# A change to a kernel

A Trainium2 kernel in raw Bass. Each change is traced through the code before it is run; then its result is given, and at the end why.

## The inputs

From the reference program:

~~~python
kernel_name = 'mk_vit_tower_d2_tok_img512_r4_66d335'
~~~

The reference program's inputs, by name, type and shape:

~~~text
x: float32 [8, 32, 32, 29]
L0_tok_W: float32 [29, 128]
L0_attn_Wq: float32 [128, 128]
L0_attn_bq: float32 [128]
L0_attn_Wk: float32 [128, 128]
L0_attn_bk: float32 [128]
L0_attn_Wv: float32 [128, 128]
L0_attn_bv: float32 [128]
L0_attn_Wo: float32 [128, 128]
L0_attn_bo: float32 [128]
L0_attn_gamma: float32 [128]
L0_attn_beta: float32 [128]
L0_ffn_attn_w: float32 [128, 1]
L0_ffn_attn_b: float32 [1]
L0_ffn_gate_w: float32 [128, 8]
L0_ffn_gate_b: float32 [8]
L0_ffn_w1: float32 [8, 128, 512]
L0_ffn_b1: float32 [8, 512]
L0_ffn_w2: float32 [8, 512, 128]
L0_ffn_b2: float32 [8, 128]
L1_attn_W_qkv: float32 [128, 384]
L1_attn_b_qkv: float32 [384]
L1_attn_W_proj: float32 [128, 128]
L1_attn_b_proj: float32 [128]
L1_ffn_Wr: float32 [128, 8]
L1_ffn_W1: float32 [8, 128, 512]
L1_ffn_b1: float32 [8, 512]
L1_ffn_W2: float32 [8, 512, 128]
L1_ffn_b2: float32 [8, 128]
~~~

## The kernel

This version passes the check below. Parts that the changes do not touch are left out, as marked.

~~~python
from contextlib import ExitStack
import concourse.bass as bass
from concourse import mybir
F32 = mybir.dt.float32
F32R = mybir.dt.float32r
BF16 = mybir.dt.bfloat16
I32 = mybir.dt.int32
U32 = mybir.dt.uint32
ALU = mybir.AluOpType
ACT = mybir.ActivationFunctionType
AX = mybir.AxisListType.X
P = 128
EPS = 1e-5
CH = 512
TPC = CH // P
ROW = P + 2
LIMIT = 60.0
class Tally:
    def __init__(self, start, parity=0):
        self.start, self.count, self.parity = start, 0, parity
    def next(self):
        self.count += 1
        return self.start + self.count
    def buffer(self):
        return (self.parity + self.count + 1) % 2
    def ends(self, count):
        assert self.count == count, (self.count, count)
# ... lines 28 to 30 left out
    def sb(self, name, shape, dt=F32):
        return self.ctx.enter_context(self.nc.sbuf_tensor(f"{self.tag}_{name}", shape, dt))
    def ps(self, name, shape):
        return self.ctx.enter_context(self.nc.psum_tensor(f"{self.tag}_{name}", shape, F32))
    def sem(self, name):
        return self.ctx.enter_context(self.nc.semaphore(f"{self.tag}_{name}"))
def split_f32r(nc, eng, hi, lo, src):
    nc.vector.tensor_copy(hi, src)
    eng.drain()
    return nc.vector.tensor_tensor(lo, src, hi.bitcast(F32), ALU.subtract)
def product(nc, out, w_hi, w_lo, x_hi, x_lo, first=True, last=True):
    nc.tensor.matmul(out, w_lo, x_hi, start=first, stop=False)
    nc.tensor.matmul(out, w_hi, x_lo, start=False, stop=False)
    return nc.tensor.matmul(out, w_hi, x_hi, start=False, stop=last)
def normalise(nc, dve, src, dst, stat, mv, veps, rs, var_done, rs_done, n, tiles=TPC):
    for i in range(tiles):
        nc.vector.bn_stats(stat[:, i, :], src(i))
    dve.drain()
    for i in range(tiles):
        nc.vector.bn_aggr(mv[:, i, :], stat[:, i, :])
    dve.drain()
    nc.vector.tensor_scalar(veps[:, :], mv[:, :, 1], EPS, None, ALU.add).then_inc(var_done, 1)
    dve.wait_ge(rs_done, n)
    for i in range(tiles):
        last = nc.vector.tensor_scalar(dst(i), src(i), mv[:, i, 0:1], rs[:, i:i + 1], ALU.subtract, ALU.mult)
    return last
def moments(nc, dve, src, stat, mv, veps, var_done, tiles=TPC):
    for i in range(tiles):
        nc.vector.bn_stats(stat[:, i, :], src(i))
    dve.drain()
    for i in range(tiles):
        nc.vector.bn_aggr(mv[:, i, :], stat[:, i, :])
    dve.drain()
    nc.vector.tensor_scalar(veps[:, :], mv[:, :, 1], EPS, None, ALU.add).then_inc(var_done, 1)
def standardise(nc, src, dst, mv, rs, tiles=TPC):
    for i in range(tiles):
        last = nc.vector.tensor_scalar(dst(i), src(i), mv[:, i, 0:1], rs[:, i:i + 1], ALU.subtract, ALU.mult)
    return last
def embed_and_attend(nc, H, ident, half, mean1, rstd1, score1, ins, B, S, D, NH):
    DH = D // NH
    T = S // P
    KT = NH
    F = ins["xT"].shape[0]
    CPB = S // CH
# ... lines 75 to 99 left out
    with ExitStack() as ctx:
# ... lines 101 to 111 left out
        bcol = c.sb("bcol", [D, 2])
        brow = c.sb("brow", [P, 5, D])
        nT = [c.sb(f"nT{ch}", [D, CH]) for ch in range(CPB)]
        nT_hi, nT_lo = ([c.sb(f"{n}{ch}", [D, CH], F32R) for ch in range(CPB)] for n in ("nT_hi", "nT_lo"))
        qf = [[c.sb(f"{n}f{ch}", [D, CH]) for ch in range(CPB)] for n in "qk"]
        sq = [[c.sb(f"{n}sq{ch}", [D, CH], BF16) for ch in range(CPB)] for n in "qk"]
# ... lines 118 to 134 left out
        dk = [nc.dram_tensor(f"kparts{p}", [D, 2, 2, HALF], F32).ap() for p in range(2)]
        psS = [c.ps(f"psS{p}", [P, 2, CH]) for p in range(NSC)]
        psO, psA = c.ps("psO", [P, CH]), c.ps("psA", [P, CH])
# ... lines 138 to 149 left out
        def rounds(batch):
            for b in range(B):
                batch(b, b % 2, b > 0, b + 1 < B)
# ... lines 153 to 333 left out
            def scores(b, par, u):
                if u >= UNITS:
                    b, par, u = b + 1, 1 - par, u - UNITS
                if u == 0:
                    pe.wait_ge(stack_in, (b + 1) * STACK)
                    pe.wait_ge(guard_in, (b + 1) * GUARD)
                hp, rest = divmod(u, UPP)
                a, kt = divmod(rest, KT)
                for p in range(2):
                    last = nc.tensor.matmul(psS[score_buffer(u)][:, p, :], ks[par][64 * p:64 * p + KG, kt, hp * P:(hp + 1) * P],
                                            queries(par, hp, p, a), start=True, stop=True)
                last.then_inc(qk_done, 1)
# ... lines 346 to 356 left out
            def turn(pair):
                pe.wait_ge(o_evac, pair + 2)
                for i in range(4):
                    last = nc.tensor.transpose(psA[:, i * P:(i + 1) * P], o_sb[:, i * P:(i + 1) * P], ident[:, :])
                last.then_inc(ht_ps, 1)
# ... lines 362 to 366 left out
            def project(pair):
                pe.wait_ge(ctxT_done, pair + 1)
                for p in range(2):
                    last = nc.tensor.matmul(psA[:, p * P:(p + 1) * P], ctxT[:, p, :], w_raw[:, 3, :], start=True, stop=True)
                last.then_inc(op_done, 1)
# ... lines 372 to 612 left out
def rank(nc, dve, out, more, same, p, lower):
    shape = list(more.shape)
    mine, theirs = p.unsqueeze(3).broadcast_to(shape), p.unsqueeze(2).broadcast_to(shape)
    nc.vector.tensor_tensor(more, theirs, mine, ALU.is_gt)
    nc.vector.tensor_tensor(same, theirs, mine, ALU.is_equal)
    dve.drain()
    nc.vector.tensor_tensor(same, same, lower.unsqueeze(1).broadcast_to(shape), ALU.mult)
    dve.drain()
    nc.vector.tensor_tensor(more, more, same, ALU.add)
    dve.drain()
    return nc.vector.tensor_reduce(out, more, AX, ALU.add)
class Items:
    def __init__(self, R, rounds, per_x, per_w):
        self.R, self.rounds, self.per_x, self.per_w = R, rounds, per_x, per_w
# ... lines 627 to 645 left out
def expert_items(nc, c, block, items, ident, rows, raw1, raw2, rawb1, rawb2, out_func, rows_wait, rows_next, weigh,
                 raw1_in, raw2_in, w1_done, w2_done, x_ps, t_ps, NB, D):
    HID = NB * P
    R = items.R
    x_hi, x_lo = ([c.sb(f"{n}{i}", [D, CH], F32R) for i in range(2)] for n in ("x_hi", "x_lo"))
# ... lines 651 to 658 left out
    psX = c.ps("psX", [P, CH])
    psT = c.ps("psT", [P, CH])
    hi_done, x_done, h_ps, g_done, lo_done, y_ps, y_done, t_read = (c.sem(n) for n in "hi_done x_done h_ps g_done lo_done y_ps y_done t_read".split())
# ... lines 662 to 665 left out
        def hidden(it, k, then=None):
# ... lines 667 to 677 left out
        def first_bits(it, k):
            j = items.x_of(it, k)
            act.wait_ge(x_ps, j + 1)
            nc.scalar.activation(x_hi[xb(it, k)][:, :], psX[:, :], ACT.Copy).then_inc(hi_done, 1)
# ... lines 682 to 751 left out
        def split_x(it, k):
            j, b = items.x_of(it, k), xb(it, k)
            dve.wait_ge(hi_done, j + 1)
            nc.vector.tensor_tensor(x_lo[b][:, :], psX[:, :], x_hi[b][:, :].bitcast(F32), ALU.subtract).then_inc(x_done, 1)
# ... lines 756 to 798 left out
    E = ins["w1"].shape[0]
    T = S // P
    NT = B * T
    K = 2
# ... lines 803 to 805 left out
        attn_b, ones = c.sb("attn_b", [P, 1]), c.sb("ones", [P, P])
# ... lines 807 to 813 left out
        lg, pr = c.sb("lg", [B, E]), c.sb("pr", [B, 1, E])
        nmx, sm, rsm = c.sb("nmx", [B, 1]), c.sb("sm", [B, 1]), c.sb("rsm", [B, 1])
        beats, ties, rk = c.sb("beats", [B, 1, E, E]), c.sb("ties", [B, 1, E, E]), c.sb("rk", [B, 1, E])
        lower = c.sb("lower", [P, E, E])
        places = c.sb("places", [P, 2, K, E])
        sel, val = c.sb("sel", [B, K, E]), c.sb("val", [B, K, E])
# ... lines 820 to 822 left out
        psX, psT = c.ps("psX", [P, CH]), c.ps("psT", [P, CH])
        tab_in, mx_done, pool_done, exp_done, gate_out, gate_in, pe_gate, dve_gate = (c.sem(n) for n in (
            "tab_in mx_done pool_done exp_done gate_out gate_in pe_gate dve_gate").split())
# ... lines 826 to 920 left out
def sequence_experts(nc, H, ident, mean1, rstd1, gate, chosen, ins, B, S, D):
    E, _, HID = ins["w1"].shape
    NB = HID // P
    T = S // P
    CPB = S // CH
    K = 2
    assert NB == 4 and CPB == 2
    with ExitStack() as ctx:
# ... lines 929 to 934 left out
        step, f_done, x_ps, t_ps, w1_done, w2_done = (c.sem(n) for n in "step f_done x_ps t_ps w1_done w2_done".split())
# ... lines 936 to 939 left out
        def _(sp):
            def load(b, r, which):
                e = sp.value_load(chosen[0:1, bass.ds(b * K + r, 1)], min_val=0, max_val=E - 1)
                if which == 1:
                    sp.dma_start(raw1[r][:, :], ins["w1"][bass.ds(e, 1), :, :].rearrange("o d h -> d (o h)")).then_inc(raw1_in[r], 16)
                    sp.dma_start(rawb1[r][:, :], ins["b1"][bass.ds(e, 1), :, :].rearrange("o p n -> p (o n)")).then_inc(raw1_in[r], 16)
                else:
                    sp.dma_start(raw2[r][:, :, :], ins["w2"][bass.ds(e, 1), :, :].rearrange("o (n p) d -> p (o n) d", p=P)).then_inc(raw2_in[r], 16)
                    sp.dma_start(rawb2[r][:, :], ins["b2"][bass.ds(e, 1), :].rearrange("o p -> p o")).then_inc(raw2_in[r], 16)
# ... lines 949 to 951 left out
            with sp.Fori(0, B - 1) as b:
                for r in range(K):
                    for which, done in ((1, w1_done), (2, w2_done)):
                        sp.wait_ge(done, b * K + (r + 1))
                        sp.sem_inc(step, 1)
                        load(b + 1, r, which)
        def rows_wait(pe, it, k):
            pe.wait_ge(f_done, items.x_of(it, k) + 1)
        def rows_next(dve, it, k, does):
            if items.new_x((k + 3) % items.R) and does(3):
                b, k = items.at(it, k, 3)
                j, ch = items.x_of(b, k), k // K
                if not (isinstance(j, int) and j == 0):
                    dve.wait_ge(x_ps, j)
# ... lines 966 to 969 left out
                last.then_inc(f_done, 1)
        def weigh(dve, psT, b, k):
            ch, r = divmod(k, K)
            dve.wait_ge(t_ps, b * items.R + (k + 3))
            out = H[:, bass.ds(b * T + ch * TPC, TPC), :]
            return nc.vector.scalar_tensor_tensor(out, psT[:, :].rearrange("p (i d) -> p i d", d=D), gate[:, bass.ds(b, 1), r], out,
                                                  ALU.mult, ALU.add)
        expert_items(nc, c, block, items, ident, lambda it, k: f, raw1, raw2, rawb1, rawb2, ACT.Gelu, rows_wait, rows_next, weigh,
# ... lines 978 to 984 stand in the diff
    T = S // P
    G = SB // SG
    E = ins["Wr"].shape[1]
# ... lines 988 to 993 stand in the diff
        f, xT = [c.sb(f"f{p}", [P, T, D]) for p in range(2)], c.sb("xT", [D, S])
        x_hi, x_lo = c.sb("x_hi", [D, S], F32R), c.sb("x_lo", [D, S], F32R)
        w_qk, w_v, w_proj, w_r = c.sb("w_qk", [D, 2, D]), c.sb("w_v", [D, D]), c.sb("w_proj", [D, D]), c.sb("w_r", [D, E])
# ... lines 997 to 1003 stand in the diff
        qk = [c.sb(n, [D, S]) for n in ("q", "k")]
        v = c.sb("v", [P, G, D])
        mx, sm = c.sb("mx", [P, G]), c.sb("sm", [P, G])
# ... lines 1007 to 1162 stand in the diff
                        last = nc.tensor.matmul(psS[a * SB:(a + 1) * SB, g * SB:(g + 1) * SB], place(qk[0], g * SG + a), place(qk[1], g * SG + a),
                                                start=True, stop=True)
                last.then_inc(s_ps, 1)
            def attend(b):
# ... lines 1167 to 1173 stand in the diff
                    last.then_inc(o_ps, 1)
# ... lines 1175 to 1253 stand in the diff
                nc.vector.reciprocal(sm[:, :], sm[:, :])
# ... lines 1255 to 1340 stand in the diff
    M = B * S // CH
    with ExitStack() as ctx:
        c = Core(nc, ctx, "g1")
        ones = c.sb("ones", [P, P])
        n_f, n_i = c.sb("n_f", [1, 1, E]), c.sb("n_i", [1, E], I32)
        mark, upto = c.sb("mark", [1, E, M]), c.sb("upto", [1, E, E])
        tiles, ends = c.sb("tiles", [1, 1, E]), c.sb("ends", [1, 1, E])
# ... lines 1348 to 1353 left out
        tab_in, ready, n_ps, counted, done, padded = (c.sem(n) for n in "tab_in ready n_ps counted done padded".split())
        with nc.Block() as block:
            @block.sync
            def _(sp):
                for dst, n in ((upto[:, :, :], "upto"), (steps[:, :, :], "steps"), (number[:, :], "number"), (pad_place[:, :, :], "pad_place")):
                    sp.dma_start(dst, ins[n]).then_inc(tab_in, 16)
                sp.wait_ge(done, 1)
                for e in range(E + 1):
                    first = e * STRIDE if e == E else e * STRIDE + sp.value_load(n_i[0:1, e:e + 1], min_val=0, max_val=B * S)
                    sp.dma_start(queue[bass.ds(first, CH), :].rearrange("(p i) c -> p i c", p=P), pad[:, :, :]).then_inc(padded, 16)
                sp.wait_ge(padded, 16 * (E + 1))
# ... lines 1365 to 1371 stand in the diff
                pe.wait_ge(ready, 1)
                nc.tensor.matmul(ps[:, 0:E], ones[:, :], counts[:, :], start=True, stop=True).then_inc(n_ps, 1)
            @block.vector
            def _(dve):
                nc.vector.memset(ones[:, :], 1.0).then_inc(ready, 1)
                nc.vector.memset(pad[:, :, :], 0.0)
                dve.drain()
                dve.wait_ge(tab_in, 16 * 4)
# ... lines 1380 to 1413 left out
def token_experts(nc, queue, result, tile_e, tile_row, ident, ins, B, S, D):
    E, _, HID = ins["W1"].shape
    NB = HID // P
    N = tile_e.shape[1]
    assert NB == 4 and N % 4 == 0
    with ExitStack() as ctx:
# ... lines 1420 to 1424 left out
        rows = [c.sb(f"rows{i}", [P, TPC, ROW]) for i in range(2)]
        meta = [c.sb(f"meta{i}", [P, TPC, 2]) for i in range(4)]
        idx = [c.sb(f"idx{i}", [P, TPC], U32) for i in range(2)]
        out = [c.sb(f"out{i}", [P, TPC, D]) for i in range(2)]
        step, x_ps, t_ps, w1_done, w2_done, meta_done, out_ready, waited = (c.sem(n) for n in "step x_ps t_ps w1_done w2_done meta_done out_ready waited".split())
        raw1_in, raw2_in, rows_in, sent = ([c.sem(f"{n}{i}") for i in range(2)] for n in ("raw1_in", "raw2_in", "rows_in", "sent"))
# ... lines 1431 to 1479 left out
        def weigh(dve, psT, it, k):
# ... lines 1481 to 1485 left out
            last = nc.vector.tensor_tensor(out[k % 2][:, :, :], psT[:, :].rearrange("p (i d) -> p i d", d=D),
# ... lines 1487 to 1492 left out
def add_results(nc, H, result, out, B, S, D):
    T = S // P
    with ExitStack() as ctx:
# ... lines 1496 to 1498 left out
        both, summed, stored = c.sem("both"), c.sem("summed"), c.sem("stored")
        with nc.Block() as block:
            def load(eng, k):
                for b in range(B):
                    rows = result[k * B * S + b * S:k * B * S + (b + 1) * S, :]
                    eng.dma_start(y[b][k][:, :, :], rows.rearrange("(t p) d -> p t d", p=P)).then_inc(y_in[b], 16)
            @block.sync
            def _(sp):
# ... lines 1507 to 1512 left out
            def _(act):
                load(act, 1)
            @block.gpsimd
            def _(pool):
# ... lines 1517 to 1520 left out
            def _(dve):
                for b in range(B):
                    dve.wait_ge(both, b + 1)
                    h = H[:, b * T:(b + 1) * T, :]
                    nc.vector.tensor_tensor(h, h, y[b][0][:, :, :], ALU.add).then_inc(summed, 1)
def tower(nc, ins, out):
    B, S, D, NH = 8, 1024, 128, 8
    nc.disable_value_cache = True
    with ExitStack() as ctx:
        c = Core(nc, ctx, "all")
        H = c.sb("H", [P, B * S // P, D])
        ident = c.sb("ident", [P, P])
        half = c.sb("half", [P, 8])
        mean1, rstd1, score1 = (c.sb(n, [P, B * S // P]) for n in ("mean1", "rstd1", "score1"))
        ld = c.sem("ld")
        with nc.Block() as block:
            @block.sync
            def _(sp):
                sp.dma_start(ident[:, :], ins["ident"]).then_inc(ld, 16)
                sp.wait_ge(ld, 16)
            @block.vector
            def _(dve):
                nc.vector.memset(half[:, :], -0.5)
        embed_and_attend(nc, H, ident, half, mean1, rstd1, score1, ins, B, S, D, NH)
        gate, chosen = c.sb("gate", [P, B, 2]), c.sb("chosen", [1, B * 2], I32)
        sequence_gates(nc, H, mean1, rstd1, score1, gate, chosen, ins, B, S, D)
        sequence_experts(nc, H, ident, mean1, rstd1, gate, chosen, ins, B, S, D)
        E = ins["Wr"].shape[1]
        K = 2
        counts = c.sb("counts", [P, E])
        tiles = -(-(K * B * S // CH + E - 1) // 4) * 4
# ... lines 1552 to 1559 stand in the diff
        token_experts(nc, queue, result, tile_e, tile_row, ident, ins, B, S, D)
        add_results(nc, H, result, out, B, S, D)
def host(inputs):
    import math
    import numpy as np
    g = {k: np.asarray(v) for k, v in inputs.items()}
    b, h, w, f = g["x"].shape
    S, D = h * w, g["L0_tok_W"].shape[1]
    pos = np.arange(2 * S, dtype=np.float32)[:, None]
# ... lines 1569 to 1577 left out
    E, B = 8, b
# ... lines 1579 to 1590 left out
    CH, K = 512, 2
    M, N = b * S // CH, -(-(K * b * S // CH + 7) // 4) * 4
    a["before"] = np.triu(np.ones((128, 128), np.float32), 1)
    a["base"] = np.tile((np.arange(8) * (b * S + CH)).astype(np.float32), (128, 1, 1))
    a["place_of"] = (np.arange(128)[:, None, None] + np.arange(K)[:, None] * b * S + np.arange(b * S // 128) * 128).astype(np.int32)
    a["upto"] = np.tril(np.ones((8, 8), np.float32))[None]
    a["steps"] = (np.arange(M) * CH).astype(np.float32)[None, None]
    a["number"] = np.arange(N).astype(np.float32)[None]
    a["pad_place"] = np.tile((K * b * S + np.arange(128)).astype(np.int32)[:, None, None], (1, 4, 1))
# ... lines 1600 to 1605 stand in the diff
def kernel(**inputs):
    import numpy as np
    import concourse.bacc as bacc
    from concourse.bass_utils import run_bass_kernel_spmd
    arrays = host(inputs)
    shape = inputs["x"].shape
    S, D = shape[1] * shape[2], inputs["L0_tok_W"].shape[1]
    nc = bacc.Bacc("TRN2", target_bir_lowering=False, num_devices=1)
    ins = {n: nc.dram_tensor(n, a.shape, mybir.dt.from_np(a.dtype), kind="ExternalInput").ap() for n, a in arrays.items()}
# ... lines 1615 to 1618 left out
~~~

## The check

Each version is built for the chip and then run in the instruction-level simulator with its race detector on. The run must end, and the outputs must be finite and agree with the reference within bounds. A version can fail by a data race, a semaphore race, a deadlock, NaN or inf, wrong values, a read of memory that it has not written, or a refusal by the build. The simulator fills memory that was never written with NaN and refuses most reads of bytes that still belong to an earlier tile. The race detector takes semaphore waits and drains, with what follows from them, as order. Queue order serves between TensorE's matmuls and transposes, except in the row-tile case below; on another engine it does not order a compute instruction's write after an earlier compute instruction's read, whatever the distance. It also counts as data races, when nothing orders them, two engines on one PSUM bank and 32-partition quadrant, reads included; two matmuls from different row tiles of one tiling mode into one bank and quadrant; and two Pool instructions in which different Q7 cores both read or both write the same 16 partitions, the cores being counted from each operand's start partition. A wait on an engine's compute instruction covers its earlier compute instructions. Most reads of SBUF or PSUM bytes last written under another tensor's name are refused, padding included.

## Change 1, to the kernel above

~~~diff
--- before.py
+++ after.py
@@ -978,7 +978,7 @@
                      raw1_in, raw2_in, w1_done, w2_done, x_ps, t_ps, NB, D)
 def send_rows(pool, queue, rows, idx, k, T, sent):
     for t in range(T):
-        pool.indirect_dma_start(queue, bass.IndirectOffsetOnAxis(ap=idx[:, k, t:t + 1], axis=0), rows[:, t, :], None).then_inc(sent, 16)
+        pool.indirect_dma_start(queue, bass.IndirectOffsetOnAxis(ap=idx[:, k, t:t + 1], axis=0), rows[:, k, t, :], None).then_inc(sent, 16)
 def block_attention(nc, H, queue, counts, row, idx, sent, ident, half, ins, B, S, D):
     SB = 32
     SG = P // SB
@@ -988,6 +988,8 @@
     CPB = S // CH
     K = 2
     SCALE = float(D // 8) ** -0.5
+    NROW = len(row)
+    HIDE = -3.0e38
     assert S == SB * SB and G == T and CPB == 2
     with ExitStack() as ctx:
         c = Core(nc, ctx, "a1")
@@ -997,7 +999,8 @@
         w_hi, w_lo = c.sb("w_hi", [D, 2, D], F32R), c.sb("w_lo", [D, 2, D], F32R)
         bcol = c.sb("bcol", [D, 3])
         brow, ones = c.sb("brow", [1, CH]), c.sb("ones", [1, P])
-        lower = c.sb("lower", [P, E, E])
+        b_hi, b_lo, ones_r = c.sb("b_hi", [1, CH], F32R), c.sb("b_lo", [1, CH], F32R), c.sb("ones_r", [1, P], F32R)
+        rev = c.sb("rev", [P, 1, E])
         before, all_ones = c.sb("before", [P, P]), c.sb("all_ones", [P, P])
         base = c.sb("base", [P, 1, E])
         place_of = c.sb("place_of", [P, K, B * T], I32)
@@ -1007,156 +1010,168 @@
         sc, pr = c.sb("sc", [P, G, SB]), c.sb("pr", [P, G, SB])
         diag = c.sb("diag", [P, G, P])
         oT, zT = c.sb("oT", [D, S]), c.sb("zT", [D, S])
-        both, sel, pos, vals = (c.sb(n, [P, T, E]) for n in ("both", "sel", "pos", "vals"))
-        slot, newc = c.sb("slot", [P, T]), c.sb("newc", [P, E])
-        stat, mv = c.sb("stat", [P, T, 6]), c.sb("mv", [P, T, 2])
-        veps, rs = c.sb("veps", [P, T]), c.sb("rs", [P, T])
-        lg, el = c.sb("lg", [P, T, E]), c.sb("el", [P, T, E])
-        beats, ties = c.sb("beats", [P, T, E, E]), c.sb("ties", [P, T, E, E])
-        rk, gm, gs = c.sb("rk", [P, T, E]), c.sb("gm", [P, T]), c.sb("gs", [P, T])
+        sel, vals = c.sb("sel", [P, K, T, E]), c.sb("vals", [P, K, T, E])
+        same, left, pos, both = (c.sb(n, [P, T, E]) for n in ("same", "left", "pos", "both"))
+        top, first_, gap, ex, den = c.sb("top", [P, K, T]), c.sb("first", [P, K, T]), c.sb("gap", [P, T]), c.sb("ex", [P, T]), c.sb("den", [P, T])
+        slot, newc = c.sb("slot", [P, K, T]), c.sb("newc", [P, E])
+        norm_x, norm_z = ((c.sb(f"stat_{n}", [P, T, 6]), c.sb(f"mv_{n}", [P, T, 2]), c.sb(f"veps_{n}", [P, T]), c.sb(f"rs_{n}", [P, T]))
+                          for n in "xz")
         psX = [c.ps(f"psX{i}", [P, CH]) for i in range(2)]
         psQ = [c.ps(f"psQ{i}", [P, CH]) for i in range(2)]
         psO = [c.ps(f"psO{i}", [P, CH]) for i in range(2)]
         psS, psR = c.ps("psS", [P, CH]), c.ps("psR", [P, CH])
         SC, TE = G * SB, T * E
-        (w_in, ready, var_done, rs_done, f_done, x_ps, hi_done, x_done, qk_ps, qk_done, v_ps, v_done, s_ps, sub_done, exp_done,
-         diag_done, o_ps, o_done, p_ps, h_done, zn_done, z_ps, z_done, l_ps, lsub_done, lexp_done, row_done, sel_done, pos_ps, slot_done, waited) = (c.sem(n) for n in (
-            "w_in ready var_done rs_done f_done x_ps hi_done x_done qk_ps qk_done v_ps v_done s_ps sub_done exp_done "
-            "diag_done o_ps o_done p_ps h_done zn_done z_ps z_done l_ps lsub_done lexp_done row_done sel_done pos_ps slot_done waited").split())
-        def rounds(eng, iteration):
-            iteration(0, 0, False, True, True)
-            iteration(1, 1, True, True, True)
-            with eng.Fori(1, B // 2 - 1) as it:
-                for i in range(2):
-                    iteration(it * 2 + i, i, True, True, True)
-            iteration(B - 2, 0, True, True, False)
-            iteration(B - 1, 1, True, False, False)
-        def roots_before(b):
-            return 2 + b * 2 if not isinstance(b, int) or b < B - 1 else 2 + (B - 2) * 2 + 1
+        (w_in, cleared, ready, var_x, root_x, var_z, root_z, f_done, x_ps, hi_done, x_done, xt_done, qk_ps, qk_done, v_ps, v_done, s_ps,
+         sub_done, exp_done, diag_done, o_ps, o_done, p_ps, h_done, zn_done, z_ps, z_done, l_ps, gap_done, ex_done, row_done, sel_done,
+         pos_ps, slot_done) = (c.sem(n) for n in (
+            "w_in cleared ready var_x root_x var_z root_z f_done x_ps hi_done x_done xt_done qk_ps qk_done v_ps v_done s_ps "
+            "sub_done exp_done diag_done o_ps o_done p_ps h_done zn_done z_ps z_done l_ps gap_done ex_done row_done sel_done "
+            "pos_ps slot_done").split())
+        W_IN = 16 * 10
         block = ctx.enter_context(nc.Block())
         @block.sync
         def _(sp):
             for dst, n in ((w_qk[:, :, :], "Wqk"), (w_v[:, :], "Wv1"), (w_proj[:, :], "Wproj"), (w_r[:, :], "Wr"),
-                           (bcol[:, :], "b_qkv"), (lower[:, :, :], "lower"), (before[:, :], "before"), (base[:, :, :], "base"),
+                           (bcol[:, :], "b_qkv"), (rev[:, :, :], "rev"), (before[:, :], "before"), (base[:, :, :], "base"),
                            (place_of[:, :, :], "place_of")):
                 sp.dma_start(dst, ins[n]).then_inc(w_in, 16)
             sp.dma_start(brow[:, :].rearrange("o (i d) -> o i d", d=D),
                          ins["b_proj"].rearrange("(o i d) -> o i d", o=1, i=1).broadcast_to([1, TPC, D])).then_inc(w_in, 16)
         @block.gpsimd
         def _(pool):
-            def root(n):
-                pool.wait_ge(var_done, n)
-                nc.gpsimd.tensor_tensor(rs[:, :], veps[:, :], half[:, 0:T], ALU.pow).then_inc(rs_done, 1)
-            def send(n, par, k):
+            def root(norm, var, root_, n):
+                pool.wait_ge(var, n + 1)
+                nc.gpsimd.tensor_tensor(norm[3][:, :], norm[2][:, :], half[:, 0:T], ALU.pow).then_inc(root_, 1)
+            def send(n, lo, hi):
                 pool.wait_ge(slot_done, n + 1)
                 pool.wait_ge(row_done, n + 1)
-                pool.sem_inc(waited, 1)
-                send_rows(pool, queue, row[par][k], idx[par], k, T, sent)
-            def iteration(b, par, z, one, two):
-                sends = not isinstance(b, int) or b >= 2
-                n = roots_before(b)
-                for i in range(2 if two else 1):
-                    if sends and two:
-                        send(b - 2, par, i)
-                    elif sends and not two and i == 0:
-                        send(b - 2, par, 0)
-                        send(b - 2, par, 1)
-                    root(n + (i + 1))
-            for i in range(2):
-                root(i + 1)
-            rounds(pool, iteration)
-            for k in range(K):
-                send(B - 2, 0, k)
+                for i in range(lo, hi):
+                    k, t = divmod(i, T)
+                    pool.indirect_dma_start(queue, bass.IndirectOffsetOnAxis(ap=idx[n % NROW][:, k, t:t + 1], axis=0),
+                                            row[n % NROW][:, k, t, :], None).then_inc(sent, 16)
+            nc.gpsimd.memset(diag[:, :, :], 0.0)
+            nc.gpsimd.memset(all_ones[:, :], 1.0)
+            nc.gpsimd.memset(counts[:, :], 0.0)
+            pool.drain()
+            pool.sem_inc(cleared, 1)
+            root(norm_x, var_x, root_x, 0)
+            root(norm_x, var_x, root_x, 1)
+            for b in range(B):
+                if b >= 2:
+                    send(b - 2, 0, 3)
+                if b + 2 < B:
+                    root(norm_x, var_x, root_x, b + 2)
+                if b >= 2:
+                    send(b - 2, 3, 12)
+                root(norm_z, var_z, root_z, b)
+                if b >= 2:
+                    send(b - 2, 12, 2 * T)
+            send(B - 2, 0, 2 * T)
         @block.scalar
         def _(act):
-            def copy_z(n):
-                if not (isinstance(n, int) and n == 0):
+            def first_bits(n, ch):
+                act.wait_ge(x_ps, n * CPB + (ch + 1))
+                nc.scalar.activation(x_hi[:, ch * CH:(ch + 1) * CH], psX[ch][:, :], ACT.Copy).then_inc(hi_done, 1)
+            def places(n, ch):
+                nc.scalar.activation(xT[:, :].rearrange("d (s i) -> d i s", i=SB)[:, ch * SB // 2:(ch + 1) * SB // 2, :],
+                                     psX[ch][:, :].rearrange("d (i s) -> d i s", s=SB), ACT.Copy).then_inc(xt_done, 1)
+            def copy_z(n, ch):
+                if n and ch == 0:
                     act.wait_ge(l_ps, n)
-                for ch in range(CPB):
-                    act.wait_ge(z_ps, n * CPB + (ch + 1))
-                    nc.scalar.activation(zT[:, ch * CH:(ch + 1) * CH], psX[ch][:, :], ACT.Copy).then_inc(z_done, 1)
-            def copy_x(n):
-                if not (isinstance(n, int) and n == 0):
-                    act.wait_ge(v_ps, n * 2)
-                for ch in range(CPB):
-                    act.wait_ge(x_ps, n * CPB + (ch + 1))
-                    nc.scalar.activation(xT[:, :].rearrange("d (s i) -> d i s", i=SB)[:, ch * SB // 2:(ch + 1) * SB // 2, :],
-                                         psX[ch][:, :].rearrange("d (i s) -> d i s", s=SB), ACT.Copy)
-                    nc.scalar.activation(x_hi[:, ch * CH:(ch + 1) * CH], psX[ch][:, :], ACT.Copy).then_inc(hi_done, 1)
-            def project_read(n):
-                if not (isinstance(n, int) and n == 0):
+                act.wait_ge(z_ps, n * CPB + (ch + 1))
+                nc.scalar.activation(zT[:, ch * CH:(ch + 1) * CH], psQ[ch][:, :], ACT.Copy).then_inc(z_done, 1)
+            def copy_rows(n):
+                act.wait_ge(zn_done, n + 1)
+                nc.scalar.activation(row[n % NROW][:, 1, :, 0:D], row[n % NROW][:, 0, :, 0:D], ACT.Copy).then_inc(row_done, 1)
+            def queries_keys(n, ch):
+                if n and ch == 0:
                     act.wait_ge(s_ps, n)
-                for m in range(4):
-                    act.wait_ge(qk_ps, n * 4 + (m + 1))
-                    ch, i = divmod(m, 2)
-                    nc.scalar.activation(qk[i][:, ch * CH:(ch + 1) * CH], psQ[m % 2][:, :], ACT.Identity, bias=bcol[:, i:i + 1]).then_inc(qk_done, 1)
-                act.wait_ge(o_ps, n * 2 + 1)
+                for i in range(2):
+                    act.wait_ge(qk_ps, n * 4 + (2 * ch + i + 1))
+                    nc.scalar.activation(qk[i][:, ch * CH:(ch + 1) * CH], psQ[i][:, :], ACT.Identity, bias=bcol[:, i:i + 1]).then_inc(qk_done, 1)
+            def values(n):
                 for h in range(2):
                     act.wait_ge(v_ps, n * 2 + (h + 1))
                     nc.scalar.activation(v[:, h * TPC:(h + 1) * TPC, :], psX[h][:, :].rearrange("p (i d) -> p i d", d=D), ACT.Copy).then_inc(v_done, 1)
+            def attended(b):
+                tokens = oT[:, :].rearrange("d (i s) -> d s i", s=SB)
+                if b:
+                    act.wait_ge(p_ps, b * 2)
+                for h in range(2):
+                    act.wait_ge(o_ps, b * 2 + (h + 1))
+                    nc.scalar.activation(tokens[:, h * SB // 2:(h + 1) * SB // 2, :], psO[h][:, :].rearrange("d (s i) -> d s i", i=SB),
+                                         ACT.Identity, bias=bcol[:, 2:3]).then_inc(o_done, 1)
             def route_exp(n):
-                act.wait_ge(lsub_done, n + 1)
-                nc.scalar.activation(el[:, :, :], lg[:, :, :], ACT.Exp).then_inc(lexp_done, 1)
-            def iteration(b, par, z, one, two):
+                act.wait_ge(gap_done, n + 1)
+                nc.scalar.activation(ex[:, :], gap[:, :], ACT.Exp).then_inc(ex_done, 1)
+            act.wait_ge(w_in, W_IN)
+            for ch in range(CPB):
+                first_bits(0, ch)
+            for ch in range(CPB):
+                places(0, ch)
+            for ch in range(CPB):
+                queries_keys(0, ch)
+            values(0)
+            for b in range(B):
+                if b + 1 < B:
+                    first_bits(b + 1, 0)
                 act.wait_ge(sub_done, b + 1)
                 nc.scalar.activation(pr[:, :, :], sc[:, :, :], ACT.Exp, scale=SCALE).then_inc(exp_done, 1)
-                if z:
-                    copy_z(b - 1)
-                tokens = oT[:, :].rearrange("d (i s) -> d s i", s=SB)
-                act.wait_ge(p_ps, b * 2 + 1)
-                for h in range(2):
-                    act.wait_ge(o_ps, b * 2 + (h + 2))
-                    nc.scalar.activation(tokens[:, h * SB // 2:(h + 1) * SB // 2, :], psO[h][:, :].rearrange("d (s i) -> d s i", i=SB), ACT.Identity, bias=bcol[:, 2:3]).then_inc(o_done, 1)
-                if one:
-                    copy_x(b + 1)
-                    project_read(b + 1)
-                if z:
+                if b + 1 < B:
+                    first_bits(b + 1, 1)
+                if b:
+                    for ch in range(CPB):
+                        copy_z(b - 1, ch)
+                if b + 1 < B:
+                    for ch in range(CPB):
+                        places(b + 1, ch)
+                if b:
+                    copy_rows(b - 1)
+                attended(b)
+                if b:
                     route_exp(b - 1)
-                copy_rows(b, par)
-            def copy_rows(n, par):
-                act.wait_ge(zn_done, n + 1)
-                nc.scalar.activation(row[par][1][:, :, 0:D], row[par][0][:, :, 0:D], ACT.Copy).then_inc(row_done, 1)
-            act.wait_ge(w_in, 16 * 10)
-            copy_x(0)
-            project_read(0)
-            rounds(act, iteration)
-            copy_z(B - 1)
+                if b + 1 < B:
+                    for ch in range(CPB):
+                        queries_keys(b + 1, ch)
+                    values(b + 1)
+            for ch in range(CPB):
+                copy_z(B - 1, ch)
+            copy_rows(B - 1)
             route_exp(B - 1)
         @block.tensor
         def _(pe):
-            def turn(n, par, free):
+            def turn(n):
                 pe.wait_ge(f_done, n + 1)
                 for ch in range(CPB):
-                    if free is not None:
-                        pe.wait_ge(free[0], free[1] + ch)
+                    if n:
+                        pe.wait_ge(v_done, (n - 1) * 2 + (ch + 1))
                     for i in range(TPC):
-                        last = nc.tensor.transpose(psX[ch][:, i * P:(i + 1) * P], f[par][:, ch * TPC + i, :], ident[:, :])
+                        last = nc.tensor.transpose(psX[ch][:, i * P:(i + 1) * P], f[n % 2][:, ch * TPC + i, :], ident[:, :])
                     last.then_inc(x_ps, 1)
-            def turn_z(n, par):
+            def turn_z(n):
                 pe.wait_ge(zn_done, n + 1)
                 for ch in range(CPB):
                     for i in range(TPC):
-                        last = nc.tensor.transpose(psX[ch][:, i * P:(i + 1) * P], row[par][0][:, ch * TPC + i, 0:D], ident[:, :])
+                        last = nc.tensor.transpose(psQ[ch][:, i * P:(i + 1) * P], row[n % NROW][:, 0, ch * TPC + i, 0:D], ident[:, :])
                     last.then_inc(z_ps, 1)
-            def project(n):
-                first = isinstance(n, int) and n == 0
-                for m in range(4):
-                    ch, i = divmod(m, 2)
-                    pe.wait_ge(x_done, n * CPB + (ch + 1))
-                    if not first or m >= 2:
-                        pe.wait_ge(qk_done, n * 4 + (m - 1))
-                    cols = slice(ch * CH, (ch + 1) * CH)
-                    product(nc, psQ[m % 2][:, :], w_hi[:, i, :], w_lo[:, i, :], x_hi[:, cols], x_lo[:, cols]).then_inc(qk_ps, 1)
+            def project(n, ch):
+                pe.wait_ge(x_done, n * CPB + (ch + 1))
+                cols = slice(ch * CH, (ch + 1) * CH)
+                for i in range(2):
+                    if ch:
+                        pe.wait_ge(qk_done, n * 4 + (i + 1))
+                    product(nc, psQ[i][:, :], w_hi[:, i, :], w_lo[:, i, :], x_hi[:, cols], x_lo[:, cols]).then_inc(qk_ps, 1)
             def place(src, s):
                 return src[:, :].rearrange("d (i s) -> d s i", s=SB)[:, s, :]
             def values(n):
+                pe.wait_ge(xt_done, n * CPB + CPB)
                 for g in range(G):
                     last = nc.tensor.matmul(psX[g // TPC][:, g % TPC * D:(g % TPC + 1) * D], xT[:, g * P:(g + 1) * P], w_v[:, :], start=True, stop=True)
                     if g % TPC == TPC - 1:
                         last.then_inc(v_ps, 1)
             def scores(n):
                 pe.wait_ge(qk_done, n * 4 + 4)
-                if not (isinstance(n, int) and n == 0):
+                if n:
                     pe.wait_ge(sub_done, n)
                 for g in range(G):
                     for a in range(SG):
@@ -1167,7 +1182,8 @@
                 pe.wait_ge(diag_done, b + 1)
                 pe.wait_ge(v_done, b * 2 + 2)
                 for h in range(2):
-                    pe.wait_ge(h_done, b * 2 + (h + 1))
+                    if b:
+                        pe.wait_ge(h_done, (b - 1) * 2 + (h + 1))
                     for i in range(TPC):
                         g = h * TPC + i
                         last = nc.tensor.matmul(psO[h][:, i * P:(i + 1) * P], v[:, g, :], diag[:, g, :], start=True, stop=True)
@@ -1175,79 +1191,81 @@
             def output(b):
                 pe.wait_ge(o_done, b * 2 + 2)
                 for h in range(2):
-                    nc.tensor.matmul(psO[h][:, :], ones[:, :], brow[:, :], start=True, stop=False)
+                    nc.tensor.matmul(psO[h][:, :], ones_r[:, :], b_lo[:, :], start=True, stop=False)
+                    nc.tensor.matmul(psO[h][:, :], ones_r[:, :], b_hi[:, :], start=False, stop=False)
                     for i in range(TPC):
                         t = h * TPC + i
                         last = nc.tensor.matmul(psO[h][:, i * P:(i + 1) * P], oT[:, t * P:(t + 1) * P], w_proj[:, :], start=False, stop=(i == TPC - 1))
                     last.then_inc(p_ps, 1)
             def logits(n):
                 pe.wait_ge(z_done, (n + 1) * CPB)
-                if not (isinstance(n, int) and n == 0):
-                    pe.wait_ge(slot_done, n)
+                if n:
+                    pe.wait_ge(sel_done, n)
                 for t in range(T):
                     last = nc.tensor.matmul(psR[:, t * E:(t + 1) * E], zT[:, t * P:(t + 1) * P], w_r[:, :], start=True, stop=True)
                 last.then_inc(l_ps, 1)
             def positions(n):
                 pe.wait_ge(sel_done, n + 1)
+                if n:
+                    pe.wait_ge(slot_done, n)
                 nc.tensor.matmul(psR[:, TE:2 * TE], before[:, :], both[:, :, :], start=True, stop=False)
                 nc.tensor.matmul(psR[:, TE:2 * TE], all_ones[:, :], counts[:, :].unsqueeze(1).broadcast_to([P, T, E]), start=False, stop=False)
                 for d in range(1, T):
                     last = nc.tensor.matmul(psR[:, TE + d * E:2 * TE], all_ones[:, :], both[:, 0:T - d, :], start=False, stop=(d == T - 1))
                 last.then_inc(pos_ps, 1)
-            def iteration(b, par, z, one, two):
-                if z:
-                    pe.wait_ge(v_done, b * 2 + 2)
-                    turn_z(b - 1, 1 - par)
+            pe.wait_ge(ready, 1)
+            pe.wait_ge(cleared, 1)
+            turn(0)
+            for ch in range(CPB):
+                project(0, ch)
+            values(0)
+            scores(0)
+            for b in range(B):
+                if b + 1 < B:
+                    turn(b + 1)
+                if b:
+                    turn_z(b - 1)
+                    logits(b - 1)
                 attend(b)
-                if z:
-                    logits(b - 1)
-                if one:
-                    turn(b + 1, 1 - par, (z_done, b * CPB - (CPB - 1)) if z else (v_done, 1))
+                if b + 1 < B:
+                    project(b + 1, 0)
                 output(b)
-                if one:
-                    project(b + 1)
-                if z:
+                if b:
                     positions(b - 1)
-                if one:
+                if b + 1 < B:
+                    project(b + 1, 1)
                     values(b + 1)
                     scores(b + 1)
-            pe.sem_inc(o_ps, 1)
-            pe.sem_inc(p_ps, 1)
-            pe.wait_ge(ready, 1)
-            turn(0, 0, None)
-            project(0)
-            values(0)
-            scores(0)
-            rounds(pe, iteration)
-            pe.wait_ge(z_done, (B - 1) * CPB)
-            turn_z(B - 1, 1)
+            turn_z(B - 1)
             logits(B - 1)
             positions(B - 1)
         @block.vector
         def _(dve):
-            norms = Tally(0)
-            def normal(n, dst, done, turns):
-                normalise(nc, dve, lambda i: H[:, bass.ds(n * T + i, 1), :], dst, stat, mv, veps, rs, var_done, rs_done,
-                          turns.next(), T).then_inc(done, 1)
-            def normal_x(n, par, turns):
-                normal(n, lambda i: f[par][:, i:i + 1, :], f_done, turns)
-            def normal_z(n, par, turns):
-                if not isinstance(n, int) or n >= 2:
-                    dve.wait_ge(sent, (n - 1) * (16 * K * T))
-                normal(n, lambda i: row[par][0][:, i:i + 1, 0:D], zn_done, turns)
+            def tile(n, i):
+                return H[:, bass.ds(n * T + i, 1), :]
+            def moments_of(n, norm, var):
+                stat, mv, veps, _ = norm
+                moments(nc, dve, lambda i: tile(n, i), stat, mv, veps, var, T)
+            def apply_x(n):
+                dve.wait_ge(root_x, n + 1)
+                standardise(nc, lambda i: tile(n, i), lambda i: f[n % 2][:, i:i + 1, :], norm_x[1], norm_x[3], T).then_inc(f_done, 1)
+            def apply_z(n):
+                dve.wait_ge(root_z, n + 1)
+                if n >= NROW:
+                    dve.wait_ge(sent, (n - NROW + 1) * (16 * K * T))
+                standardise(nc, lambda i: tile(n, i), lambda i: row[n % NROW][:, 0, i:i + 1, 0:D], norm_z[1], norm_z[3], T).then_inc(zn_done, 1)
             def split_x(n):
-                if not (isinstance(n, int) and n == 0):
-                    dve.wait_ge(v_ps, n * 2)
                 for ch in range(CPB):
                     cols = slice(ch * CH, (ch + 1) * CH)
                     dve.wait_ge(hi_done, n * CPB + (ch + 1))
                     nc.vector.tensor_tensor(x_lo[:, cols], psX[ch][:, :], x_hi[:, cols].bitcast(F32), ALU.subtract).then_inc(x_done, 1)
-            def attention(b):
+            def shift(b):
                 s = psS[:, 0:SC].rearrange("p (g j) -> p g j", j=SB)
                 dve.wait_ge(s_ps, b + 1)
                 nc.vector.tensor_reduce(mx[:, :], s, AX, ALU.max)
                 dve.drain()
                 nc.vector.tensor_tensor(sc[:, :, :], s, mx[:, :].unsqueeze(2).broadcast_to([P, G, SB]), ALU.subtract).then_inc(sub_done, 1)
+            def weights(b):
                 dve.wait_ge(exp_done, b + 1)
                 nc.vector.tensor_reduce(sm[:, :], pr[:, :, :], AX, ALU.add)
                 dve.drain()
@@ -1255,86 +1273,91 @@
                 dve.drain()
                 nc.vector.tensor_tensor(pr[:, :, :], pr[:, :, :], sm[:, :].unsqueeze(2).broadcast_to([P, G, SB]), ALU.mult)
                 dve.drain()
-                dve.wait_ge(o_ps, b * 2 + 1)
+                if b:
+                    dve.wait_ge(o_ps, b * 2)
                 for a in range(SG):
                     rows = slice(a * SB, (a + 1) * SB)
                     last = nc.vector.transpose(diag[rows, :, rows], pr[rows, :, :])
                 last.then_inc(diag_done, 1)
             def add(b):
                 for h in range(2):
-                    dve.wait_ge(p_ps, b * 2 + (h + 2))
+                    dve.wait_ge(p_ps, b * 2 + (h + 1))
                     out = H[:, bass.ds(b * T + h * TPC, TPC), :]
                     nc.vector.tensor_tensor(out, out, psO[h][:, :].rearrange("p (i d) -> p i d", d=D), ALU.add).then_inc(h_done, 1)
+                dve.drain()
             def choose(n):
+                whole = [P, T, E]
+                order = rev[:, :, :].broadcast_to(whole)
+                lg = psR[:, 0:TE].rearrange("p (t e) -> p t e", e=E)
                 dve.wait_ge(l_ps, n + 1)
-                whole = [P, T, E]
-                nc.vector.tensor_copy(lg[:, :, :], psR[:, 0:TE].rearrange("p (t e) -> p t e", e=E))
-                dve.drain()
-                rank(nc, dve, rk[:, :, :], beats[:, :, :, :], ties[:, :, :, :], lg[:, :, :], lower[:, :, :])
-                nc.vector.tensor_reduce(gm[:, :], lg[:, :, :], AX, ALU.max)
-                dve.drain()
-                nc.vector.tensor_tensor(lg[:, :, :], lg[:, :, :], gm[:, :].unsqueeze(2).broadcast_to(whole), ALU.subtract).then_inc(lsub_done, 1)
-                nc.vector.tensor_scalar(both[:, :, :], rk[:, :, :], 2.0, None, ALU.is_lt).then_inc(sel_done, 1)
+                for k, src in ((0, lg), (1, left[:, :, :])):
+                    nc.vector.tensor_reduce(top[:, k, :], src, AX, ALU.max)
+                    dve.drain()
+                    nc.vector.tensor_tensor(same[:, :, :], src, top[:, k, :].unsqueeze(2).broadcast_to(whole), ALU.is_equal)
+                    dve.drain()
+                    nc.vector.tensor_tensor(same[:, :, :], same[:, :, :], order, ALU.mult)
+                    dve.drain()
+                    nc.vector.tensor_reduce(first_[:, k, :], same[:, :, :], AX, ALU.max)
+                    dve.drain()
+                    nc.vector.tensor_tensor(sel[:, k, :, :], order, first_[:, k, :].unsqueeze(2).broadcast_to(whole), ALU.is_equal)
+                    dve.drain()
+                    if k == 0:
+                        nc.vector.scalar_tensor_tensor(left[:, :, :], sel[:, 0, :, :], HIDE, lg, ALU.mult, ALU.add)
+                        dve.drain()
+                nc.vector.tensor_tensor(both[:, :, :], sel[:, 0, :, :], sel[:, 1, :, :], ALU.add).then_inc(sel_done, 1)
+                nc.vector.tensor_tensor(gap[:, :], top[:, 1, :], top[:, 0, :], ALU.subtract).then_inc(gap_done, 1)
                 dve.drain()
                 nc.vector.tensor_reduce(newc[:, :], both[:, :, :].rearrange("p t e -> p e t"), AX, ALU.add)
-            def route(n, par):
-                whole = [P, T, E]
-                dve.wait_ge(lexp_done, n + 1)
-                nc.vector.tensor_tensor(el[:, :, :], el[:, :, :], both[:, :, :], ALU.mult)
-                dve.drain()
-                nc.vector.tensor_reduce(gs[:, :], el[:, :, :], AX, ALU.add)
-                dve.drain()
-                nc.vector.reciprocal(gs[:, :], gs[:, :])
-                dve.drain()
-                nc.vector.tensor_tensor(el[:, :, :], el[:, :, :], gs[:, :].unsqueeze(2).broadcast_to(whole), ALU.mult)
+            def route(n):
+                r = row[n % NROW]
+                dve.wait_ge(ex_done, n + 1)
+                nc.vector.tensor_scalar(den[:, :], ex[:, :], 1.0, None, ALU.add)
                 dve.wait_ge(pos_ps, n + 1)
                 nc.vector.tensor_tensor(pos[:, :, :], psR[:, TE:2 * TE].rearrange("p (t e) -> p t e", e=E),
-                                        base[:, :, :].broadcast_to(whole), ALU.add)
+                                        base[:, :, :].broadcast_to([P, T, E]), ALU.add)
+                dve.drain()
+                nc.vector.reciprocal(r[:, 0, :, D + 1:D + 2], den[:, :].unsqueeze(2))
+                nc.vector.tensor_tensor(vals[:, :, :, :], sel[:, :, :, :], pos[:, :, :].unsqueeze(1).broadcast_to([P, K, T, E]), ALU.mult)
+                dve.drain()
+                nc.vector.tensor_tensor(r[:, 1, :, D + 1:D + 2], ex[:, :].unsqueeze(2), r[:, 0, :, D + 1:D + 2], ALU.mult)
+                nc.vector.tensor_reduce(slot[:, :, :], vals[:, :, :, :], AX, ALU.add)
+                nc.vector.tensor_copy(r[:, :, :, D:D + 1].bitcast(I32), place_of[:, :, n * T:(n + 1) * T].unsqueeze(3))
                 nc.vector.tensor_tensor(counts[:, :], counts[:, :], newc[:, :], ALU.add)
-                for k in range(K):
-                    dve.drain()
-                    nc.vector.tensor_scalar(sel[:, :, :], rk[:, :, :], float(k), None, ALU.is_equal)
-                    dve.drain()
-                    nc.vector.tensor_tensor(vals[:, :, :], sel[:, :, :], pos[:, :, :], ALU.mult)
-                    dve.drain()
-                    nc.vector.tensor_reduce(slot[:, :], vals[:, :, :], AX, ALU.add)
-                    dve.drain()
-                    nc.vector.tensor_copy(idx[par][:, k, :], slot[:, :])
-                    nc.vector.tensor_tensor(vals[:, :, :], sel[:, :, :], el[:, :, :], ALU.mult)
-                    dve.drain()
-                    nc.vector.tensor_reduce(row[par][k][:, :, D + 1:D + 2], vals[:, :, :], AX, ALU.add)
-                    nc.vector.tensor_copy(row[par][k][:, :, D:D + 1].bitcast(I32), place_of[:, k, bass.ds(n * T, T)].unsqueeze(2))
+                dve.drain()
+                nc.vector.tensor_copy(idx[n % NROW][:, :, :], slot[:, :, :])
                 dve.drain()
                 dve.sem_inc(slot_done, 1)
-            def iteration(b, par, z, one, two):
-                turns = Tally(roots_before(b))
-                attention(b)
-                if two:
-                    normal_x(b + 2, par, turns)
-                if one:
+            moments_of(0, norm_x, var_x)
+            nc.vector.memset(ones[:, :], 1.0)
+            dve.drain()
+            nc.vector.tensor_copy(ones_r[:, :], ones[:, :])
+            dve.wait_ge(w_in, W_IN)
+            split_f32r(nc, dve, b_hi[:, :], b_lo[:, :], brow[:, :])
+            split_f32r(nc, dve, w_hi[:, :, :], w_lo[:, :, :], w_qk[:, :, :]).then_inc(ready, 1)
+            apply_x(0)
+            dve.drain()
+            moments_of(1, norm_x, var_x)
+            split_x(0)
+            apply_x(1)
+            dve.wait_ge(cleared, 1)
+            for b in range(B):
+                shift(b)
+                if b + 2 < B:
+                    moments_of(b + 2, norm_x, var_x)
+                weights(b)
+                if b + 1 < B:
                     split_x(b + 1)
-                if z:
+                if b:
                     choose(b - 1)
+                if b + 2 < B:
+                    apply_x(b + 2)
                 add(b)
-                dve.drain()
-                normal_z(b, par, turns)
-                if z:
-                    route(b - 1, 1 - par)
-                turns.ends(2 if two else 1)
-            dve.sem_inc(h_done, 2)
-            nc.vector.memset(diag[:, :, :], 0.0)
-            nc.vector.memset(ones[:, :], 1.0)
-            nc.vector.memset(all_ones[:, :], 1.0)
-            nc.vector.memset(counts[:, :], 0.0)
-            dve.wait_ge(w_in, 16 * 10)
-            split_f32r(nc, dve, w_hi[:, :, :], w_lo[:, :, :], w_qk[:, :, :]).then_inc(ready, 1)
-            turns = Tally(0)
-            normal_x(0, 0, turns)
-            split_x(0)
-            normal_x(1, 1, turns)
-            rounds(dve, iteration)
+                moments_of(b, norm_z, var_z)
+                if b:
+                    route(b - 1)
+                apply_z(b)
             choose(B - 1)
-            route(B - 1, 1)
+            route(B - 1)
 def plan_tiles(nc, queue, counts, row, idx, sent, tile_e, tile_row, ins, E, B, S, D):
     STRIDE = B * S + CH
     N = tile_e.shape[1]
@@ -1365,7 +1388,7 @@
             @block.gpsimd
             def _(pool):
                 for k in range(2):
-                    send_rows(pool, queue, row[1][k], idx[1], k, S // P, sent)
+                    send_rows(pool, queue, row[(B - 1) % len(row)], idx[(B - 1) % len(row)], k, S // P, sent)
                 pool.wait_ge(sent, B * 16 * 2 * (S // P))
             @block.tensor
             def _(pe):
@@ -1552,8 +1575,8 @@
         tile_e, tile_row = c.sb("tile_e", [1, tiles], I32), c.sb("tile_row", [1, tiles], I32)
         queue = nc.dram_tensor("queue", [E * (B * S + CH) + CH, ROW], F32).ap()
         result = nc.dram_tensor("result", [K * B * S, D], F32).ap()
-        row = [[c.sb(f"row{p}{k}", [P, S // P, ROW]) for k in range(K)] for p in range(2)]
-        idx = [c.sb(f"idx{p}", [P, K, S // P], U32) for p in range(2)]
+        row = [c.sb(f"row{p}", [P, K, S // P, ROW]) for p in range(3)]
+        idx = [c.sb(f"idx{p}", [P, K, S // P], U32) for p in range(3)]
         sent = c.sem("sent")
         block_attention(nc, H, queue, counts, row, idx, sent, ident, half, ins, B, S, D)
         plan_tiles(nc, queue, counts, row, idx, sent, tile_e, tile_row, ins, E, B, S, D)
@@ -1600,6 +1623,7 @@
     T = S // 128
     a["own"] = np.tile((np.arange(B * T)[:, None] // T == np.arange(B)).astype(np.float32), (128, 1, 1))
     a["lower"] = np.tile(np.tril(np.ones((E, E), np.float32), -1), (128, 1, 1))
+    a["rev"] = np.tile((E - np.arange(E)).astype(np.float32), (128, 1, 1))
     r, e = np.meshgrid(np.arange(2), np.arange(E), indexing="ij")
     a["places"] = np.tile(np.stack([r, e]).astype(np.float32), (128, 1, 1, 1))
     return {k: np.ascontiguousarray(v) for k, v in a.items()}
~~~

### Trace

1. Hunks in order.
 - `send_rows`: source becomes `rows[:, k, t, :]`.
 - Constants and buffers: `NROW`, `HIDE`, `b_hi`, `b_lo`, `ones_r`, `rev`; `sel` and `vals` gain a K dimension; `beats` and `ties` go; separate `norm_x` and `norm_z` tiles. The eight PSUM tiles stay: psX0/1, psQ0/1, psO0/1, psS, psR.
 - Semaphores: `cleared`, `var_x/z`, `root_x/z`, `xt_done`, `gap_done`, `ex_done` added; `waited` and the initial offsets of `o_ps`, `p_ps`, `h_done` dropped. Loops are unrolled.
 - Pool: memsets, two root chains, sends split 3/9/4.
 - Scalar: `copy_x` is split into `first_bits` and `places`; z is read from psQ.
 - PE: z transposes go to psQ, waits change, bias goes through F32R.
 - Vector: `moments`/`standardise`, a new `choose` and `route`, `sent` wait for `n >= NROW`.
 - `plan_tiles`, `tower` and `host`: three-slot `row` and `idx`, and the array `rev`.

2. Inputs and set-up. `w_in` gets nine loads plus `brow`, 160 = `W_IN`. `rev` is `[128,1,8]` on both sides. `ones_r` is written after `dve.drain()` following the memset. `b_hi`, `b_lo`, `w_hi`, `w_lo` precede `ready`, which PE waits on. `diag`, `all_ones`, `counts` are memset by Pool, drained, then `sem_inc(cleared, 1)`; PE and Vector both wait for 1. Every new operand is written first.

3. Space. One more `row` slot is 2*8*130*4 = 8320 bytes per partition. `beats` and `ties` give back 4096. The total cannot be formed, because other allocations are left out. Net growth is a few KiB.

4. psX, first trip. Does the split of `copy_x` leave two engines in one bank? Batch 0 on ScalarE runs `first_bits(0,0)`, `first_bits(0,1)`, `places(0,0)`, `places(0,1)`. The increment is on `nc.scalar.activation(x_hi..., psX[ch]...).then_inc(hi_done, 1)`. The old code put the xT read before that increment. Now `places` reads `psX[ch][:, :].rearrange(...)` after it, and has no wait.
 VectorE in `split_x(0)` runs `dve.wait_ge(hi_done, n * CPB + (ch + 1))`: 1 for ch 0, 2 for ch 1. It then reads `psX[ch]` and increments `x_done`. Both `hi_done` increments precede `places(0,0)`, so neither wait covers it. In the other direction `x_done` is waited on only by PE in `project`; `places(0, ch)` precedes ScalarE's `queries_keys`, so nothing reaches it by way of PE. ScalarE and VectorE can read psX0, all four quadrants, at once.

5. The psX pair in a middle trip, b = 3. ScalarE: `first_bits(4,0)`, wait `sub_done` 4, exp, `first_bits(4,1)`, `copy_z(2, ch)`, `places(4, ch)`. `copy_z(2)` waits on `l_ps` 2 and `z_ps` 5 and 6; those come from `logits(1)` and `turn_z(2)`, which rests on `zn_done` 3. None follows `split_x(4)`. VectorE: `weights(3)` waits on `exp_done` 4 and `o_ps` 6, both before the places reads; then `split_x(4)` waits on `hi_done` 9 and 10, again before them. The pair stays unordered up to batch 7, the last. The Trainium skill's PSUM page says that a ScalarE read with a VectorE read on one bank and quadrant raises a collision too; the check counts reads as well.

6. Other psX orders. `turn(n)` waits `v_done` (n-1)*2+ch+1, so `values(n-1)` has been read. `values(n)` waits `xt_done` n*2+2, and earlier PE waits on `x_done` cover `split_x(n)`. PE against both readers is closed; only reader against reader is open. For x_hi, `queries_keys(n)` waits on the last `qk_ps` before `first_bits(n+1)`.

7. psQ. `turn_z(b-1)` overwrites psQ after `scores(b)` waited `qk_done` b*4+4. `project(b+1,0)` follows `logits(b-1)`, which waited `z_done` b*2. Closed.

8. psR. `logits(n)` no longer waits `slot_done`. Could `route(n-1)` still read the position half? `logits(n)` needs `z_done`, thus `z_ps`, thus `zn_done` n+1, from `apply_z(n)`, which VectorE issues after `route(n-1)`. A wait on it covers the earlier read. `positions(n)` waits `sel_done` n+1, which covers `choose(n)`'s logits reads, and `slot_done` n. Closed.

9. psO. `attend(b)` waits `h_done` 2(b-1)+h+1, and `output(b)` waits `o_done` 2b+2. `add(b)` waits `p_ps` 2b+h+1. ScalarE's `attended(b)` rewrites oT after `p_ps` 2b. `diag` is rewritten after `o_ps` 2b. In these waits the removed offsets are matched by `if b` guards or by counts one lower.

10. Routing values. Equal logits get the largest `rev`, thus the lowest index. `HIDE` is -3.0e38, finite. The weights are 1/(1+ex) and ex/(1+ex) with ex = exp(second - first). Drains stand between dependent steps. These agree with a two-way softmax.

11. Row slots. `apply_z(3)` waits `sent` for (3-3+1)*256 = 256, meaning batch 0. Can other increments meet that? Before `root_z` of batch 3, Pool has issued `send(1, 0, 3)` and `send(1, 3, 12)`: 12 DMAs, up to 192 more on the same semaphore. VectorE waits on that root first, so 448 can be in flight when 256 is tested. The Trainium skill's DMA page warns that shared semaphores let later completions fill an earlier count, and that two DMAs are not ordered even on one queue. The old wait, (n-1)*256, named every send issued so far. This is a second fault, in the semaphore class, reached only at batch 3.

12. End of the block. `plan_tiles` sends slot (8-1)%3 = 1, which batch 7 wrote. The final count 8*256 covers every send.

13. Ranking. The psX pair has no ordering path from batch 0 onward and is met before any row is sent. The `sent` wait comes three batches later and would show as a semaphore race. No deadlock was found. The forecast is a data race: ScalarE `places` against VectorE `split_x` in one PSUM bank.

Verdict before the run: it fails with a data race (chance of passing: 7 in 100).

### Result

The version failed with a data race.

~~~text
PsumBankConflict: PSUM bank conflict (core 0): DVE READ(a1_psX0) and the earlier Activation READ(a1_psX0) both use PSUM bank 0, partitions 0-31, and nothing orders them: the earlier instruction is Activation instruction #835 and engine DVE is only synchronized with Activation instructions through #833.
Prior Instruction I-13964 : ACT Activation out=[dt.float32@a1_xT_set:[[1024, 128], [1, 16], [32, 32]]] in=[dt.float32@a1_psX0_set:[[512, 128], [1, 512]], 0, 1, 0] func=ActivationFunctionType.Copy  update:S[a1_xt_done]++1
Current Instruction I-15295 : DVE TensorTensor wait:S[a1_hi_done]>=1 out=[dt.float32r@a1_x_lo_set:[[1024, 128], [1, 512]]] in=[dt.float32@a1_psX0_set:[[512, 128], [1, 512]], dt.float32@a1_x_hi_set:[[1024, 128], [1, 512]]] op=AluOpType.subtract  update:S[a1_x_done]++1
~~~

## Trying a fix

Steps 4 and 5 found it: Activation #835 is `places(0, 0)`, incrementing `a1_xt_done`; the DVE read is `split_x(0)`, whose `a1_hi_done` >= 1 reaches only #833, `first_bits(0, 0)`. `places` must await `x_done`. Step 11's `sent` slip is also mended, by one semaphore per slot.

~~~diff
--- before.py
+++ after.py
@@ -1049,5 +1049,5 @@
                     k, t = divmod(i, T)
                     pool.indirect_dma_start(queue, bass.IndirectOffsetOnAxis(ap=idx[n % NROW][:, k, t:t + 1], axis=0),
-                                            row[n % NROW][:, k, t, :], None).then_inc(sent, 16)
+                                            row[n % NROW][:, k, t, :], None).then_inc(sent[n % NROW], 16)
             nc.gpsimd.memset(diag[:, :, :], 0.0)
             nc.gpsimd.memset(all_ones[:, :], 1.0)
@@ -1074,4 +1074,5 @@
                 nc.scalar.activation(x_hi[:, ch * CH:(ch + 1) * CH], psX[ch][:, :], ACT.Copy).then_inc(hi_done, 1)
             def places(n, ch):
+                act.wait_ge(x_done, n * CPB + (ch + 1))
                 nc.scalar.activation(xT[:, :].rearrange("d (s i) -> d i s", i=SB)[:, ch * SB // 2:(ch + 1) * SB // 2, :],
                                      psX[ch][:, :].rearrange("d (i s) -> d i s", s=SB), ACT.Copy).then_inc(xt_done, 1)
@@ -1253,5 +1254,5 @@
                 dve.wait_ge(root_z, n + 1)
                 if n >= NROW:
-                    dve.wait_ge(sent, (n - NROW + 1) * (16 * K * T))
+                    dve.wait_ge(sent[n % NROW], (n // NROW) * (16 * K * T))
                 standardise(nc, lambda i: tile(n, i), lambda i: row[n % NROW][:, 0, i:i + 1, 0:D], norm_z[1], norm_z[3], T).then_inc(zn_done, 1)
             def split_x(n):
@@ -1389,6 +1390,7 @@
             def _(pool):
                 for k in range(2):
-                    send_rows(pool, queue, row[(B - 1) % len(row)], idx[(B - 1) % len(row)], k, S // P, sent)
-                pool.wait_ge(sent, B * 16 * 2 * (S // P))
+                    send_rows(pool, queue, row[(B - 1) % len(row)], idx[(B - 1) % len(row)], k, S // P, sent[(B - 1) % len(row)])
+                for i in range(len(row)):
+                    pool.wait_ge(sent[i], len(range(i, B, len(row))) * 16 * 2 * (S // P))
             @block.tensor
             def _(pe):
@@ -1578,5 +1580,5 @@
         row = [c.sb(f"row{p}", [P, K, S // P, ROW]) for p in range(3)]
         idx = [c.sb(f"idx{p}", [P, K, S // P], U32) for p in range(3)]
-        sent = c.sem("sent")
+        sent = [c.sem(f"sent{p}") for p in range(3)]
         block_attention(nc, H, queue, counts, row, idx, sent, ident, half, ins, B, S, D)
         plan_tiles(nc, queue, counts, row, idx, sent, tile_e, tile_row, ins, E, B, S, D)
~~~

`places(n, ch)` now follows the matching `split_x`, which depends on `first_bits` but on no later ScalarE work, so no cycle arises. Each slot's next sends follow `slot_done`, hence the `apply_z` wait; final counts are 768, 768 and 512. Two semaphores are added and no buffer. The risks are another ordering gap after batch 0, values never yet compared, and a use of `sent` in left-out lines. Chance of passing: 77 in 100.

The patched version passed the check.

The run confirms both mends together in the simulator: the ScalarE read of psX now follows the VectorE read, and each row slot counts its own sends. The patched version was not run on a chip. The patch cures the fault and takes back no line of the change. It gives up that `places` may run before the matching `split_x`. One reason given with the patch is too short: in the loop `split_x(b + 1)` also comes after the wait of `weights(b)` on `exp_done`, and ScalarE issues that exp after `first_bits(b + 1, 0)`. The exp still precedes `places(b + 1, ch)`, so there is no cycle. The `sent` hunks were not tested alone, so the run does not prove them needed.

## Why change 1 failed

The rule is in the check and in the Trainium skill's PSUM page: two different engines on one bank and quadrant collide, reads included. Before the change, `copy_x` issued the `xT` read ahead of the `x_hi` read that carried `.then_inc(hi_done, 1)`, so one wait covered both.

On trn2 overlapping reads would be harmful: that page reports the collision error and mostly wrong read data. Whether they overlap in this kernel on a chip is not run.

The trace in hindsight. The forecast was right for the right cause. Steps 4 and 5 decided it, and they hold.

Step 3 misjudges "Net growth is a few KiB": the printed tiles before padding add 16032 bytes and free 6592, net 9440 bytes, about 9.2 KiB. That did not affect the outcome.

Step 11's second fault recounts correctly: 256 is tested while 448 can be in flight, and more once Pool goes on past that root to `send(1, 12, 16)`. No run reached it, because the first run stopped at the psX pair and the patched version gives each slot its own count. The failure does not settle steps 7 to 10; that the patched version keeps those lines and passes supports them in the simulator only.

To carry over. When one engine's accesses to a PSUM bank are split or reordered around a semaphore increment, check that something still orders each of them against another engine's access to the same bank and 32-partition quadrant, even if both engines only read.
